# A change to a kernel

A Trainium2 kernel in Tile for eight cores. Each change is traced through the code before it is run; then its result is given, and at the end why.

## The inputs

From the reference program:

~~~python
kernel_name = 'mk_conv_seq_d2_conv_nchw512_r2_c874f6'
~~~

The reference program's inputs, by name, type and shape, before any split over the cores:

~~~text
x: bfloat16 [4, 256, 32, 32]
L0_conv_gn_w: bfloat16 [256]
L0_conv_gn_b: bfloat16 [256]
L0_conv_wq: bfloat16 [256, 256]
L0_conv_bq: bfloat16 [256]
L0_conv_wk: bfloat16 [256, 256]
L0_conv_bk: bfloat16 [256]
L0_conv_wv: bfloat16 [256, 256]
L0_conv_bv: bfloat16 [256]
L0_conv_wo: bfloat16 [256, 256]
L0_conv_bo: bfloat16 [256]
L1_conv_wb: bfloat16 [32, 256]
L1_conv_bb: bfloat16 [32]
L1_conv_wc: bfloat16 [32, 256]
L1_conv_bc: bfloat16 [32]
L1_conv_wd: bfloat16 [256, 256]
L1_conv_bd: bfloat16 [256]
L1_conv_alpha: bfloat16 [1]
L1_conv_beta: bfloat16 [1]
~~~

## The kernel

This version passes the check below.

~~~python
import numpy as np
import ml_dtypes
import concourse.tile as tile
from concourse import bass, mybir
from concourse.libnrt import PhysicalAddress, get_dma_mask_from_physical, logical_to_physical_core_id
BF = mybir.dt.bfloat16
F32 = mybir.dt.float32
AF = mybir.ActivationFunctionType
ALU = mybir.AluOpType
AX = mybir.AxisListType
ET = mybir.EngineType
EPS = 1e-5
def input_shard_spec():
    return {"x": (("core_a", "core_b"), None, None, None)}
def _phys(arm, rank):
    base = arm.logical - arm.logical % 8
    p = logical_to_physical_core_id(base + rank, arm.node_id_4, trn_type="TRN2")
    return PhysicalAddress.from_phys(p, node_id=arm.node_id_4), p
def kernel(tc, ins, outs):
    nc = tc.nc
    PE, ACT, DVE, POOL, SP = nc.tensor, nc.scalar, nc.vector, nc.gpsimd, nc.sync
    cst_np = np.concatenate(
        [np.eye(128), np.kron(np.eye(16), np.ones((8, 8))) / 8.0, (np.arange(128) % 64 == 32)[:, None] * np.ones((1, 2))],
        axis=1,
    ).astype(ml_dtypes.bfloat16)
    cst_d = nc.inline_tensor(cst_np, name="cst_c")
    with (
        tc.sbuf_pool(name="w", bufs=1) as wp,
        tc.sbuf_pool(name="work", bufs=2) as kp,
        tc.psum_pool(name="ps", bufs=2) as pp,
        tc.manual_schedule(engines={ET.PE, ET.Activation, ET.DVE, ET.SP, ET.Pool}),
    ):
        body(tc, nc, ins, outs[0], cst_d, wp, kp, pp, PE, ACT, DVE, POOL, SP)
def body(tc, nc, ins, out, cst_d, wp, kp, pp, PE, ACT, DVE, POOL, SP):
    def W(shape, dt, name):
        return wp.tile(list(shape), dt, name=name)
    def psT(shape=(128, 1024), dt=BF):
        return pp.tile(list(shape), dt, name="T", tag="T")
    def psO(shape=(128, 512), dt=F32):
        return pp.tile(list(shape), dt, name="O", tag="O")
    def psS():
        return pp.tile([128, 1024], F32, name="S", tag="S")
    x_sb = W([128, 2, 1024], BF, "x_sb")
    fcx = [W([128, 4, 128], BF, "fcx0"), W([128, 4, 128], BF, "fcx1")]
    fdx = [W([128, 4, 514], BF, "fdx0"), W([128, 4, 514], BF, "fdx1")]
    x1T = fdx[0][:, :, 258:514]
    x1To = fdx[1][:, :, 258:514]
    gA = W([128, 8, 2, 256], BF, "gA")
    gB = W([128, 8, 2, 256], BF, "gB")
    attT = W([128, 2, 2, 128], BF, "attT")
    cc_cm = tc.collective(
        replica_groups=[list(range(8))],
        shared_outs=[fcx[1][:], fdx[1][:], attT[:], gA[:], gB[:]],
        sems=18,
    )
    cc = cc_cm.__enter__()
    warm = W([128, 512], BF, "warm")
    DVE.memset(warm[:], 0.0)
    ACT.preload_act_table_set("natural_log_exp_and_others")
    xv = ins["x"][0].rearrange("(t p) h w -> p t (h w)", p=128)
    for t in range(2):
        for hh in range(2):
            SP.dma_start(out=x_sb[:, t, hh * 512 : hh * 512 + 512], in_=xv[:, t, hh * 512 : hh * 512 + 512])
    def wload(eng, name):
        t = W([128, 2, 256], BF, name)
        eng.dma_start(out=t[:], in_=ins[name][:, :].rearrange("(t p) c -> p t c", p=128))
        return t
    def row(ap):
        return ap.rearrange("(t p) -> t p", t=1)
    wk = wload(SP, "L0_conv_wk")
    wq = wload(SP, "L0_conv_wq")
    cst = W([128, 258], BF, "cst")
    SP.dma_start(out=cst[:], in_=cst_d[:, :])
    eye = cst[:, 0:128]
    va = W([6, 128], BF, "va")
    for i, n in enumerate(["L0_conv_gn_w", "L0_conv_gn_b", "L0_conv_bq"]):
        POOL.dma_start(out=va[2 * i : 2 * i + 2, :], in_=ins[n][:].rearrange("(t p) -> t p", p=128))
    vb = W([5, 128], BF, "vb")
    POOL.memset(vb[:], 0.0)
    POOL.dma_start(out=vb[0:1, 0:32], in_=row(ins["L1_conv_bb"][:]))
    for i, n in enumerate(["L0_conv_bv", "L1_conv_bd"]):
        POOL.dma_start(out=vb[2 * i + 1 : 2 * i + 3, :], in_=ins[n][:].rearrange("(t p) -> t p", p=128))
    wo = wload(SP, "L0_conv_wo")
    wv = wload(SP, "L0_conv_wv")
    bo_row = W([1, 256], BF, "bo_row")
    ab = W([1, 2], BF, "ab")
    SP.dma_start(out=bo_row[:], in_=row(ins["L0_conv_bo"][:]))
    SP.dma_start(out=ab[:, 0:1], in_=row(ins["L1_conv_alpha"][:]))
    SP.dma_start(out=ab[:, 1:2], in_=row(ins["L1_conv_beta"][:]))
    wd = wload(SP, "L1_conv_wd")
    wbc = W([64, 256], BF, "wbc")
    SP.dma_start(out=wbc[0:32, :], in_=ins["L1_conv_wb"][:, :])
    SP.dma_start(out=wbc[32:64, :], in_=ins["L1_conv_wc"][:, :])
    halfv = DVE.partition_id() % 2
    halfp = POOL.partition_id() % 2
    halft = PE.partition_id() % 2
    ones = W([1, 128], BF, "ones")
    DVE.memset(ones[:], 1.0)
    POOL.memset(fdx[0][:, :, 256:258], 1.0)
    wbT = W([128, 2, 2, 128], BF, "wbT")
    nmx = W([128, 4, 128], BF, "nmx")
    ind = W([128, 1], F32, "ind")
    ws = psS()
    for _ in range(8):
        PE.matmul(ws[:, 0:512], lhsT=warm[:, 0:128], rhs=warm[:], start=True, stop=True)
    grp = W([128, 128], F32, "grp")
    st = W([128, 4, 6], F32, "st")
    m0 = W([128, 2], F32, "m0")
    mv = W([128, 2, 2], F32, "mv")
    sa = W([128, 2], F32, "sa")
    junk = W([128, 512], BF, "junk")
    xT = W([128, 8, 256], BF, "xT")
    def sqm(m):
        DVE.scalar_tensor_tensor(out=m[:, 1:2], in0=m[:, 0:1], scalar=m[:, 0:1], in1=m[:, 1:2], op0=ALU.mult, op1=ALU.add)
    DVE.bn_stats(out=st[:, 0, :], in_=x_sb[:, 0, 0:512])
    ACT.activation(out=junk[:], in_=x_sb[:, 0, 512:1024], func=AF.Copy, scale=1.0 / 1024, accum_out=sa[:, 0:1])
    ACT.activation(out=junk[:], in_=x_sb[:, 0, 512:1024], func=AF.Square, scale=1.0 / 32, accum_out=sa[:, 1:2])
    DVE.bn_stats(out=st[:, 2, :], in_=x_sb[:, 1, 0:512])
    DVE.bn_aggr(out=m0[:], in_=st[:, 0, :])
    DVE.bn_stats(out=st[:, 3, :], in_=x_sb[:, 1, 512:1024])
    sqm(m0[:])
    DVE.bn_aggr(out=mv[:, 1, :], in_=st[:, 2:4, :].rearrange("p a b -> p (a b)"))
    DVE.scalar_tensor_tensor(out=mv[:, 0, :], in0=m0[:], scalar=0.5, in1=sa[:], op0=ALU.mult, op1=ALU.add)
    sqm(mv[:, 1, :])
    ACT.copy(out=grp[:], in_=cst[:, 128:256])
    MT = W([128, 2, 256], BF, "MT")
    MTs = [W([128, 256], BF, "MTs0"), W([128, 256], BF, "MTs1")]
    mps = psS()[:].rearrange("p (a b) -> p a b", a=2)
    for t in range(2):
        for o in range(2):
            PE.matmul(mps[:, t, 0:256], lhsT=wq[:, o, t * 128 : t * 128 + 128], rhs=wk[:, o, :], start=o == 0, stop=o == 1)
    ACT.mul(out=MT[:], in_=mps[:, :, 0:256], mul=1.0 / 16.0)
    gps = psO((128, 8))
    g4 = gps[:, 0:4].rearrange("p (a b) -> p a b", b=2)
    PE.matmul(gps[:, 0:4], lhsT=grp[:], rhs=mv[:].rearrange("p a b -> p (a b)"), start=True, stop=True)
    vps = psT((128, 16))
    PE.transpose(vps[:, 0:6], va[:], eye[0:6, 0:6])
    xtp = [psT(), None]
    def xtr(t):
        for b in range(8):
            PE.transpose(xtp[t][:, b * 128 : b * 128 + 128], x_sb[:, t, b * 128 : b * 128 + 128], eye)
    xtr(0)
    def wtr(w, tp):
        for o in range(2):
            for t in range(2):
                PE.transpose(tp[:, t, o * 128 : o * 128 + 128], w[:, o, t * 128 : t * 128 + 128], eye)
    wop = psO((128, 2, 256), BF)
    wtr(wo, wop)
    gm = W([128, 2], F32, "gm")
    var = W([128, 2], F32, "var")
    nm2 = W([128, 2], F32, "nm2")
    lv = W([128, 2], F32, "lv")
    rstd = W([128, 2], F32, "rstd")
    vc = W([128, 6], F32, "vc")
    vd = W([128, 5], F32, "vd")
    gw16 = W([128, 2], F32, "gw16")
    bq16 = W([128, 2], BF, "bq16")
    gbb = W([128, 2], BF, "gbb")
    DVE.tensor_copy(out=gm[:], in_=g4[:, :, 0])
    DVE.tensor_scalar(out=gw16[:], in0=vps[:, 0:2], scalar1=1.0 / 16, scalar2=None, op0=ALU.mult)
    DVE.scalar_tensor_tensor(out=nm2[:], in0=gm[:], scalar=-1.0, in1=gm[:], op0=ALU.mult, op1=ALU.mult)
    DVE.tensor_scalar(out=bq16[:], in0=vps[:, 4:6], scalar1=1.0 / 16, scalar2=None, op0=ALU.mult)
    DVE.scalar_tensor_tensor(out=var[:], in0=g4[:, :, 1], scalar=EPS, in1=nm2[:], op0=ALU.add, op1=ALU.add)
    DVE.tensor_copy(out=gbb[:], in_=vps[:, 2:4])
    DVE.tensor_copy(out=vc[:], in_=vps[:, 0:6])
    im = ACT.mul(out=MTs[0][:], in_=mps[:, 0, 0:256], mul=gw16[:, 0:1])
    ACT.activation(out=lv[:], in_=var[:], func=AF.Ln)
    ACT.activation(out=rstd[:], in_=lv[:], func=AF.Exp, scale=-0.5)
    im2 = DVE.tensor_scalar(out=MTs[1][:], in0=mps[:, 1, 0:256], scalar1=gw16[:, 1:2], scalar2=None, op0=ALU.mult)
    tc.declare_no_dep(im2.ins, im.ins, reason="separate PSUM banks")
    for t in range(2):
        cs = slice(t * 128, t * 128 + 128)
        for o in range(2):
            PE.matmul(gps[:, 4 + t : 5 + t], lhsT=wk[:, o, cs], rhs=bq16[:, o : o + 1], start=o == 0, stop=False)
        for o in range(2):
            PE.matmul(gps[:, 4 + t : 5 + t], lhsT=MT[:, o, cs], rhs=gbb[:, o : o + 1], start=False, stop=o == 1)
    POOL.tensor_copy(out=vb[0:1, 64:96], in_=vb[0:1, 0:32])
    POOL.memset(wbT[:], 0.0)
    POOL.memset(nmx[:], 0.0)
    POOL.tensor_copy(out=ind[:], in_=cst[:, 256:257])
    PE.transpose(vps[:, 6:11], vb[:], eye[0:5, 0:5])
    uw = W([128, 2], F32, "uw")
    DVE.tensor_copy(out=uw[:], in_=gps[:, 4:6])
    DVE.tensor_copy(out=vd[:], in_=vps[:, 6:11])
    xtp[1] = psT()
    xtr(1)
    woT = W([128, 2, 256], BF, "woT")
    ACT.copy(out=woT[:], in_=wop[:])
    z = W([128, 2, 512], BF, "z")
    def mkz(b):
        for t in range(2):
            DVE.tensor_scalar(
                out=z[:, t, b * 256 : b * 256 + 256], in0=x_sb[:, t, bass.ds(halfv * 512 + b * 256, 256)],
                scalar1=gm[:, t : t + 1], scalar2=rstd[:, t : t + 1], op0=ALU.subtract, op1=ALU.mult,
            )
    mkz(0)
    s = W([128, 2], F32, "s")
    us = W([128, 2], F32, "us")
    DVE.tensor_tensor(out=s[:], in0=rstd[:], in1=vc[:, 0:2], op=ALU.mult)
    DVE.tensor_tensor(out=us[:], in0=uw[:], in1=s[:], op=ALU.mult)
    u = [W([128, 512], BF, "u0"), W([128, 512], BF, "u1")]
    def mku(b):
        qs = slice(b * 256, b * 256 + 256)
        ups = [psO((128, 256)), psO((128, 256))]
        for k in range(2):
            for t in range(2):
                PE.matmul(ups[t][:], lhsT=MTs[k][:, t * 128 : t * 128 + 128], rhs=z[:, k, qs], start=k == 0, stop=k == 1)
        ACT.activation(out=u[0][:, qs], in_=ups[0][:], func=AF.Identity, scale=s[:, 0:1], bias=us[:, 0:1])
        DVE.tensor_scalar(out=u[1][:, qs], in0=ups[1][:], scalar1=uw[:, 1:2], scalar2=s[:, 1:2], op0=ALU.add, op1=ALU.mult)
    mku(0)
    mkz(1)
    M2 = W([128, 2, 256], BF, "M2")
    M2s = W([128, 2, 256], BF, "M2s")
    ps = psS()[:, 0:512].rearrange("p (a b) -> p a b", a=2)
    for t in range(2):
        for m in range(2):
            PE.matmul(ps[:, t, :], lhsT=wv[:, m, t * 128 : t * 128 + 128], rhs=woT[:, m, :], start=m == 0, stop=m == 1)
    ACT.copy(out=M2[:], in_=ps)
    for t in range(2):
        ACT.mul(out=M2s[:, t, :], in_=ps[:, t, :], mul=s[:, t : t + 1])
    tb = W([128, 2], F32, "tb")
    tbc = W([128, 4, 128], BF, "tbc")
    POOL.tensor_tensor(out=tb[:], in0=gm[:], in1=s[:], op=ALU.mult)
    POOL.tensor_tensor(out=tb[:], in0=vc[:, 2:4], in1=tb[:], op=ALU.subtract)
    for t in range(2):
        POOL.tensor_copy(out=tbc[:, t, :], in_=tb[:, t : t + 1].to_broadcast([128, 128]))
    for t in range(2):
        POOL.tensor_copy(out=tbc[:, 2 + t, :], in_=vd[:, 1 + t : 2 + t].to_broadcast([128, 128]))
    S = [None] * 4
    nm = [None] * 4
    P = [None] * 4
    l = [None] * 4
    r = [None] * 4
    pt = [None] * 4
    y0 = [None] * 4
    nh = [None] * 4
    fps = [None] * 4
    def sS(i, split=False):
        S[i] = psS()
        q = slice(i * 128, i * 128 + 128)
        if split:
            nh[i] = kp.tile([128, 3], F32, name="nh", bufs=4)
        for hh in range(2):
            ks = slice(hh * 512, hh * 512 + 512)
            for t in range(2):
                im = PE.matmul(S[i][:, ks], lhsT=u[t][:, q], rhs=x_sb[:, t, ks], start=t == 0, stop=t == 1)
                if split and hh:
                    tc.declare_no_dep(im.ins, ir.ins, reason="separate PSUM banks")
            if split:
                ir = DVE.tensor_reduce(out=nh[i][:, hh : hh + 1], in_=S[i][:, ks], axis=AX.X, op=ALU.max, negate=True)
        if split:
            mnh(i)
    def mx(i):
        nm[i] = kp.tile([128, 1], F32, name="nm", bufs=4)
        DVE.tensor_reduce(out=nm[i][:], in_=S[i][:], axis=AX.X, op=ALU.max, negate=True)
    def mnh(i):
        nm[i] = kp.tile([128, 1], F32, name="nm", bufs=4)
        DVE.tensor_tensor(out=nm[i][:], in0=nh[i][:, 0:1], in1=nh[i][:, 1:2], op=ALU.min)
    def ex(i):
        P[i] = kp.tile([128, 1024], BF, name="P")
        l[i] = kp.tile([128, 1], F32, name="l", bufs=4)
        ACT.activation(out=P[i][:], in_=S[i][:], func=AF.Exp, bias=nm[i][:, 0:1], accum_out=l[i][:])
    def rc(i):
        r[i] = kp.tile([128, 1], F32, name="r", bufs=4)
        DVE.reciprocal(out=r[i][:], in_=l[i][:])
    def sT(i):
        tp = psT()
        for j in range(8):
            PE.transpose(tp[:, j * 128 : j * 128 + 128], P[i][:, j * 128 : j * 128 + 128], eye)
        p2 = kp.tile([128, 1024], BF, name="pt")
        DVE.tensor_copy(out=p2[:], in_=tp[:])
        pt[i] = [p2[:, j * 128 : j * 128 + 128] for j in range(8)]
    def sPV(i, mid=None):
        o = psO((128, 2, 128))
        for ct in range(2):
            if ct and mid:
                mid()
            for j in range(8):
                PE.matmul(o[:, ct, :], lhsT=xT[:, j, ct * 128 : ct * 128 + 128], rhs=pt[i][j], start=j == 0, stop=j == 7)
        y0[i] = kp.tile([128, 2, 128], BF, name="y0")
        ACT.copy(out=y0[i][:], in_=o[:])
    def sX(i):
        o = psO((128, 256))
        for ct in range(2):
            PE.matmul(o[:], lhsT=y0[i][:, ct, :], rhs=M2s[:, ct, :], start=ct == 0, stop=ct == 1)
        DVE.scalar_tensor_tensor(out=x1T[:, i, :], in0=o[:], scalar=r[i][:, 0:1], in1=xres[:, i, :], op0=ALU.mult, op1=ALU.add)
    x1 = W([128, 2, 512], BF, "x1")
    fb = W([128, 512], BF, "fb")
    def sTr(i):
        tp = psT((128, 2, 128))
        for t in range(2):
            PE.transpose(tp[:, t, :], x1T[:, i, t * 128 : t * 128 + 128], eye)
        (DVE.tensor_copy if i % 2 else ACT.copy)(out=x1[:, :, i * 128 : i * 128 + 128], in_=tp[:])
    def sF(i):
        if i < 2:
            o = psS()
            fps[i] = [o[:, 0:128], o[:, 128:256], o[:, 512:768]]
        elif i == 2:
            o = psO()
            fps[i] = [o[:, 0:128], o[:, 128:256], o[:, 256:512]]
        else:
            o = psT((128, 512), F32)
            fps[i] = [psO((128, 128))[:], o[:, 128:256], o[:, 256:512]]
    def fmm(i, ks):
        q = slice(i * 128, i * 128 + 128)
        for k in ks:
            for t in range(2):
                if k < 2:
                    PE.matmul(fps[i][k], lhsT=wbT[:, t, 1 - k], rhs=x1[:, t, q], start=t == 0, stop=t == 1)
                else:
                    PE.matmul(fps[i][2], lhsT=x1[:, t, q], rhs=wdT[:, t, :], start=t == 0, stop=t == 1)
    evds = []
    def evc(i, eng=ACT):
        if eng is ACT:
            ACT.activation(out=fcx[0][:, i, :], in_=fps[i][0], func=AF.Identity, bias=ind[:, 0:1])
        else:
            DVE.tensor_scalar(out=fcx[0][:, i, :], in0=fps[i][0], scalar1=ind[:, 0:1], scalar2=None, op0=ALU.add)
    def evd(i):
        evds.append(ACT.copy(out=fdx[0][:, i, 0:256], in_=fps[i][2]))
    def evb(i, eng=ACT):
        dst = fb[:, i * 128 : i * 128 + 128]
        if eng is DVE:
            im = DVE.tensor_scalar(out=dst, in0=fps[i][1], scalar1=vd[:, 0:1], scalar2=None, op0=ALU.add)
            tc.declare_no_dep(im.ins, evds[i].ins, reason="separate PSUM banks")
        else:
            ACT.activation(out=dst, in_=fps[i][1], func=AF.Identity, bias=vd[:, 0:1])
    sS(0, True)
    ACT.copy(out=xT[:, :, 0:128], in_=xtp[0][:].rearrange("p (a b) -> p a b", b=128))
    mku(1)
    DVE.tensor_copy(out=xT[:, :, 128:256], in_=xtp[1][:].rearrange("p (a b) -> p a b", b=128))
    sS(1)
    ex(0)
    mx(1)
    c2p = psO((128, 260))
    PE.matmul(c2p[:, 256:258], lhsT=ones[:], rhs=ab[:], start=True, stop=True)
    PE.matmul(c2p[:, 0:256], lhsT=ones[:], rhs=bo_row[:], start=True, stop=False)
    for m in range(2):
        PE.matmul(c2p[:, 0:256], lhsT=tbc[:, 2 + m, :], rhs=woT[:, m, :], start=False, stop=False)
    for m in range(2):
        PE.matmul(c2p[:, 0:256], lhsT=tbc[:, m, :], rhs=M2[:, m, :], start=False, stop=m == 1)
    c2c = W([128, 260], F32, "c2c")
    abv = c2c[:, 256:258]
    ACT.copy(out=c2c[:, 0:258], in_=c2p[:, 0:258])
    abd = W([128, 2], F32, "abd")
    POOL.tensor_scalar(out=abd[:], in0=vd[:, 3:5], scalar1=abv[:, 0:1], scalar2=None, op0=ALU.mult)
    xres = W([128, 4, 256], F32, "xres")
    for i in range(4):
        POOL.tensor_tensor(out=xres[:, i, :], in0=xT[:, bass.ds(halfp * 4 + i, 1), :].rearrange("p a b -> p (a b)"), in1=c2c[:, 0:256], op=ALU.add)
    wdT = W([128, 2, 256], BF, "wdT")
    wdp = psO((128, 2, 256), BF)
    wtr(wd, wdp)
    rc(0)
    DVE.tensor_scalar(out=wdT[:], in0=wdp[:], scalar1=abv[:, 0:1], scalar2=None, op0=ALU.mult)
    sT(0)
    ex(1)
    sS(2)
    mx(2)
    rc(1)
    tp = psO((128, 2, 64), BF)
    for t in range(2):
        PE.transpose(tp[:, t, :], wbc[:, t * 128 : t * 128 + 128], eye[0:64, 0:64])
    for t in range(2):
        DVE.tensor_copy(
            out=wbT[:, t].rearrange("p a (r k) -> p a r k", r=2)[:, :, :, 0:32],
            in_=tp[:, t, :].rearrange("p (a r k) -> p a r k", a=2, r=1).to_broadcast([128, 2, 2, 32]),
        )
    sT(1)
    sS(3)
    ex(2)
    mx(3)
    rc(2)
    sPV(0)
    sT(2)
    sX(0)
    ex(3)
    rc(3)
    sPV(1)
    sTr(0)
    sT(3)
    sX(1)
    sPV(2)
    sPV(3, lambda: sX(2))
    sTr(1)
    sF(0)
    fmm(0, (0, 1, 2))
    evc(0)
    evd(0)
    sX(3)
    evb(0, DVE)
    sTr(2)
    sF(1)
    fmm(1, (0, 1, 2))
    evc(1)
    evb(1)
    evd(1)
    sTr(3)
    sF(2)
    fmm(2, (0, 1, 2))
    evc(2)
    evb(2)
    evd(2)
    sF(3)
    fmm(3, (0,))
    evc(3, DVE)
    A = psO((128, 256))
    def attn(k, i, first=False, last=False):
        PE.matmul(A[:], lhsT=fdx[k][:, i, bass.ds(halft * 128 + 258, 128)], rhs=fdx[k][:, i, 258:514], start=first, stop=last)
    S[0], S[1] = psS(), psS()
    nodep = []
    mt = [None]
    def s1(dst, i, hh, k0, k1, g):
        q = slice(i * 128, i * 128 + 128)
        rows = slice(64 * g, 64 * g + 64)
        return PE.matmul(dst, lhsT=fb[rows, q], rhs=fcx[hh][rows, k0:k1, :], start=True, stop=True, tile_position=(64 * g, 0))
    def s1h(i, hh, e):
        c = hh * 512 + e * 256
        return s1(S[i][:, c : c + 256], i, hh, 2 * e, 2 * e + 2, hh)
    def mxh(i, e, src, ax=AX.X):
        if e == 0:
            nh[i] = kp.tile([128, 3], F32, name="nh", bufs=4)
        return DVE.tensor_reduce(out=nh[i][:, e : e + 1], in_=src, axis=ax, op=ALU.max, negate=True)
    sq = {}
    def evs(i, e, src):
        sq[i, e] = kp.tile([128, 512], BF, name="sq", bufs=4)
        ACT.copy(out=sq[i, e][:], in_=src)
    def mxs(i, e):
        if e == 0:
            nh[i] = kp.tile([128, 3], F32, name="nh", bufs=4)
        jk = kp.tile([128, 512], BF, name="jk")
        DVE.tensor_scalar(
            out=jk[:], in0=sq[i, e][:], scalar1=-1.0, scalar2=3.0e38, op0=ALU.mult, op1=ALU.min, accum_out=nh[i][:, e : e + 1]
        )
    def mn2(i):
        DVE.tensor_tensor(out=nh[i][:, 0:1], in0=nh[i][:, 0:1], in1=nh[i][:, 2:3], op=ALU.min)
    def mnx(i):
        a, b = [nh[i][:, k : k + 1].rearrange("p (a b) -> p a b", b=1).to_broadcast([128, 2, 1]) for k in range(2)]
        DVE.tensor_tensor(out=nmx[:, i].rearrange("p (a b) -> p a b", b=64)[:, :, 32:33], in0=a, in1=b, op=ALU.min)
    def mtr(i):
        PE.transpose(mt[0][:, i, :], nmx[:, i, :], eye)
    def fbrow(i):
        q = slice(i * 128, i * 128 + 128)
        DVE.tensor_tensor(out=fb[:, q], in0=mt[0][:, i, :], in1=fb[:, q], op=ALU.add)
    def st(i):
        S[i] = S[i] if i < 2 else psS()
        q = slice(i * 128, i * 128 + 128)
        for k in range(4):
            for hh in range(2):
                rows = slice(64 * hh, 64 * hh + 64)
                PE.matmul(S[i][:, hh * 512 + k * 128 : hh * 512 + k * 128 + 128], lhsT=fcx[hh][rows, k, :], rhs=fb[rows, q], start=True, stop=True, tile_position=(64 * hh, 0))
    def expt(i, n):
        pt[i] = kp.tile([128, 1024], BF, name="pq", bufs=4)
        w = 1024 // n
        for h in range(n):
            ACT.activation(out=pt[i][:, h * w : h * w + w], in_=S[i][:, h * w : h * w + w], func=AF.Exp)
    G = [None] * 4
    def pv(i, j0=0, j1=8):
        if j0 == 0 and G[i] is None:
            G[i] = psT((128, 512), F32)[:] if i < 2 else psO()[:] if i == 2 else psS()[:, 0:512]
        for j in range(j0, j1):
            PE.matmul(G[i][:, 0:257], lhsT=pt[i][:, j * 128 : j * 128 + 128], rhs=fdx[j // 4][:, j % 4, 0:257], start=j == 0, stop=j == 7)
    for i in range(2):
        s1h(i, 0, 0)
    fmm(3, (1, 2))
    evd(3)
    evb(3)
    for i in range(2):
        nodep.append(mxh(i, 0, S[i][:, 0:256]))
    for arm in tc.SwitchCoreId([ET.Pool], n=256):
        rank = arm.logical % 8
        pa, p = _phys(arm, rank ^ 1)
        mask = get_dma_mask_from_physical(arm.pa.phys, p)
        for k, i in ((0, 0), (0, 1), (1, 0), (1, 1), (0, 2), (0, 3), (1, 2), (1, 3)):
            ex_t = (fcx, fdx)[k]
            cc.remote_dma(ex_t[1][:, i, :], ex_t[0][:, i, :], remote_sem=cc.sems[2 if k else i // 2], pid=pa.pnc, routing_id=pa.rid, dma_engine_mask=mask)
    for i in range(2):
        cc.wait_inc(cc.sems[i], 32, acquire=[fcx[1][:, 2 * i : 2 * i + 2, :]])
    cc.wait_inc(cc.sems[2], 64, acquire=[fdx[1][:]])
    for i in range(2):
        im = s1h(i, 1, 0)
        tc.declare_no_dep(im.ins, nodep[i].ins, reason="separate PSUM banks")
    for i in range(2):
        mxh(i, 2, S[i][:, 512:768])
        if i:
            mn2(0)
    S2 = [psT((128, 512), F32), psT((128, 512), F32)]
    for h in range(2):
        s1(S2[0][:, h * 256 : h * 256 + 256], 2, h, 0, 2, 0)
    evs(2, 0, S2[0][:])
    for i in range(4):
        attn(0, i, first=i == 0)
    for i in range(2):
        for hh in range(2):
            s1h(i, hh, 1)
    for h in range(2):
        s1(S2[1][:, h * 256 : h * 256 + 256], 2, h, 2, 4, 1)
    evs(2, 1, S2[1][:])
    S3 = psT((128, 512), F32)
    s1(S3[:], 3, 0, 0, 4, 0)
    evs(3, 0, S3[:])
    for i in range(4):
        attn(1, i, last=i == 3)
    x2 = W([128, 2, 512], F32, "x2")
    for g in range(2):
        for t in range(2):
            POOL.tensor_scalar(
                out=x2[:, t, g * 256 : g * 256 + 256], in0=x1[:, t, g * 256 : g * 256 + 256],
                scalar1=2.0, scalar2=abd[:, t : t + 1], op0=ALU.mult, op1=ALU.add,
            )
    E = W([128, 256], BF, "E")
    En = W([128, 256], BF, "En")
    la = W([128, 1], F32, "la")
    ra = W([128, 1], F32, "ra")
    mn = W([128, 1], F32, "mn")
    y = [None] * 4
    oT = [None] * 4
    def attx(i):
        t = psO((128, 256)) if i == 0 else psS() if i == 3 else psT((128, 256), F32)
        oT[i] = t[:, 0:256].rearrange("p (a b) -> p a b", a=2)
        for t in range(2):
            for dt in range(2):
                PE.matmul(
                    oT[i][:, t, :], lhsT=attT[:, t, dt, :],
                    rhs=x1[:, dt, i * 128 : i * 128 + 128], start=t == 0 and dt == 0, stop=False,
                )
    def mky(i):
        r[i] = kp.tile([128, 1], F32, name="r", bufs=4)
        y[i] = kp.tile([128, 256], BF, name="y", bufs=4)
        DVE.reciprocal(out=r[i][:], in_=G[i][:, 256:257])
        DVE.tensor_scalar(out=y[i][:], in0=G[i][:, 0:256], scalar1=r[i][:, 0:1], scalar2=None, op0=ALU.mult)
    def otr(i):
        for t in range(2):
            PE.matmul(oT[i][:, t, :], lhsT=y[i][:, t * 128 : t * 128 + 128], rhs=eye, start=False, stop=t == 1)
    def evo(i):
        h = slice((i % 2) * 128, (i % 2) * 128 + 128)
        DVE.scalar_tensor_tensor(
            out=(gA, gB)[i // 2][:, 0, :, h], in0=oT[i], scalar=1.0,
            in1=x2[:, :, i * 128 : i * 128 + 128], op0=ALU.mult, op1=ALU.add,
        )
    def late(i):
        return S[i][:].rearrange("p (h e n) -> p e h n", h=2, e=2)[:, 1]
    mxh(0, 1, late(0), AX.XY)
    mn2(1)
    mnx(0)
    mt[0] = psO((128, 4, 128), BF)
    mtr(0)
    mxh(1, 1, late(1), AX.XY)
    S[0] = psS()
    S[1] = psS()
    def dummy(t, n):
        for _ in range(n):
            PE.matmul(t[:, 0:512], lhsT=warm[:, 0:128], rhs=warm[:], start=True, stop=True)
    S3 = psT((128, 512), F32)
    s1(S3[:], 3, 1, 0, 4, 1)
    evs(3, 1, S3[:])
    fbrow(0)
    mnx(1)
    st(0)
    expt(0, 1)
    mtr(1)
    mxs(2, 0)
    mxs(2, 1)
    fbrow(1)
    mnx(2)
    dummy(S[1], 1)
    st(1)
    expt(1, 1)
    mtr(2)
    mxs(3, 0)
    DVE.tensor_reduce(out=mn[:], in_=A[:], axis=AX.X, op=ALU.min)
    ACT.activation(out=E[:], in_=A[:], func=AF.Exp, bias=mn[:, 0:1], scale=-1.0, accum_out=la[:])
    fbrow(2)
    mxs(3, 1)
    G[0] = psT((128, 512), F32)[:]
    dummy(G[0], 1)
    pv(0, 0, 4)
    mnx(3)
    mtr(3)
    st(2)
    expt(2, 1)
    fbrow(3)
    pv(0, 4, 8)
    DVE.reciprocal(out=ra[:], in_=la[:])
    DVE.tensor_scalar(out=En[:], in0=E[:], scalar1=ra[:, 0:1], scalar2=abv[:, 1:2], op0=ALU.mult, op1=ALU.mult)
    tp = psO((128, 2, 128), BF)
    for t in range(2):
        PE.transpose(tp[:, t, :], En[:, t * 128 : t * 128 + 128], eye)
    st(3)
    expt(3, 2)
    DVE.tensor_copy(out=attT[:, bass.ds(halfv, 1)], in_=tp[:].rearrange("p (u t) c -> p u t c", u=1))
    for arm in tc.SwitchCoreId([ET.Pool], n=256):
        rank = arm.logical % 8
        pa, p = _phys(arm, rank ^ 1)
        mask = get_dma_mask_from_physical(arm.pa.phys, p)
        cc.remote_dma(attT[:, rank % 2], attT[:, rank % 2], remote_sem=cc.sems[17], pid=pa.pnc, routing_id=pa.rid, dma_engine_mask=mask)
    cc.wait_inc(cc.sems[17], 16, acquire=[attT[:]])
    mky(0)
    pv(1)
    mky(1)
    attx(0)
    attx(1)
    otr(0)
    evo(0)
    pv(2, 0, 3)
    otr(1)
    evo(1)
    pv(2, 3, 8)
    mky(2)
    attx(2)
    pv(3, 0, 4)
    otr(2)
    evo(2)
    pv(3, 4, 8)
    mky(3)
    attx(3)
    otr(3)
    evo(3)
    ov = out[:, :, :, :].rearrange("b (t p) (f g h) w -> p t b f g (h w)", p=128, f=2, g=2)
    for arm in tc.SwitchCoreId([ET.Pool, ET.SP, ET.Activation], n=256):
        rank = arm.logical % 8
        if rank:
            pa, p = _phys(arm, 0)
            mask = get_dma_mask_from_physical(arm.pa.phys, p)
            for k, gt in enumerate([gA, gB]):
                cc.remote_dma(gt[:, rank], gt[:, 0], remote_sem=cc.sems[2 + 7 * k + rank], pid=pa.pnc, routing_id=pa.rid, dma_engine_mask=mask)
        else:
            n = 0
            for k, gt in enumerate([gA, gB]):
                for rr in (0, 1, 2, 4, 5, 6, 3, 7):
                    if rr:
                        inc = bin(get_dma_mask_from_physical(_phys(arm, rr)[1], arm.pa.phys)).count("1")
                        cc.wait_inc(cc.sems[2 + 7 * k + rr], inc, acquire=[gt[:, rr]])
                    (SP, ACT)[n % 2].dma_start(out=ov[:, :, rr // 2, rr % 2, k], in_=gt[:, rr])
                    n += 1
    cc_cm.__exit__(None, None, None)
~~~

## The check

Each version is built for the chip and then run in the instruction-level simulator with its race detector on. The run must end, and the outputs must be finite and agree with the reference within bounds. A version can fail by a data race, a semaphore race, a deadlock, NaN or inf, wrong values, a read of memory that it has not written, or a refusal by the build. The simulator fills memory that was never written with NaN and refuses most reads of bytes that still belong to an earlier tile. Tile gives a tile its slot at its first write; tiles of one tag take their slots in the order in which the code first writes them, while other ready work may be reordered; a deadlock over slots is found when the kernel is built. The race detector takes semaphore waits and drains, with what follows from them, as order. Queue order serves between TensorE's matmuls and transposes, except in the row-tile case below; on another engine it does not order a compute instruction's write after an earlier compute instruction's read, whatever the distance. It also counts as data races, when nothing orders them, two engines on one PSUM bank and 32-partition quadrant, reads included; two matmuls from different row tiles of one tiling mode into one bank and quadrant; and two Pool instructions in which different Q7 cores both read or both write the same 16 partitions, the cores being counted from each operand's start partition. A wait on an engine's compute instruction covers its earlier compute instructions. Most reads of SBUF or PSUM bytes last written under another tensor's name are refused, padding included.

## Change 1, to the kernel above

~~~diff
--- before.py
+++ after.py
@@ -75,33 +75,32 @@
     va = W([6, 128], BF, "va")
     for i, n in enumerate(["L0_conv_gn_w", "L0_conv_gn_b", "L0_conv_bq"]):
         POOL.dma_start(out=va[2 * i : 2 * i + 2, :], in_=ins[n][:].rearrange("(t p) -> t p", p=128))
-    vb = W([5, 128], BF, "vb")
+    vb = W([7, 128], BF, "vb")
     POOL.memset(vb[:], 0.0)
-    POOL.dma_start(out=vb[0:1, 0:32], in_=row(ins["L1_conv_bb"][:]))
-    for i, n in enumerate(["L0_conv_bv", "L1_conv_bd"]):
+    for i, n in enumerate(["L0_conv_bv", "L0_conv_bo", "L1_conv_bd"]):
         POOL.dma_start(out=vb[2 * i + 1 : 2 * i + 3, :], in_=ins[n][:].rearrange("(t p) -> t p", p=128))
     wo = wload(SP, "L0_conv_wo")
     wv = wload(SP, "L0_conv_wv")
-    bo_row = W([1, 256], BF, "bo_row")
-    ab = W([1, 2], BF, "ab")
-    SP.dma_start(out=bo_row[:], in_=row(ins["L0_conv_bo"][:]))
-    SP.dma_start(out=ab[:, 0:1], in_=row(ins["L1_conv_alpha"][:]))
-    SP.dma_start(out=ab[:, 1:2], in_=row(ins["L1_conv_beta"][:]))
     wd = wload(SP, "L1_conv_wd")
     wbc = W([64, 256], BF, "wbc")
     SP.dma_start(out=wbc[0:32, :], in_=ins["L1_conv_wb"][:, :])
     SP.dma_start(out=wbc[32:64, :], in_=ins["L1_conv_wc"][:, :])
+    ab = W([128, 2], BF, "ab")
+    for g in range(2):
+        SP.dma_start(out=vb[0:1, 64 * g : 64 * g + 32], in_=row(ins["L1_conv_bb"][:]))
+    SP.dma_start(out=ab[:, 0:1], in_=ins["L1_conv_alpha"][:].partition_broadcast(128))
+    SP.dma_start(out=ab[:, 1:2], in_=ins["L1_conv_beta"][:].partition_broadcast(128))
     halfv = DVE.partition_id() % 2
     halfp = POOL.partition_id() % 2
     halft = PE.partition_id() % 2
-    ones = W([1, 128], BF, "ones")
-    DVE.memset(ones[:], 1.0)
+    mhalf = W([128, 2], F32, "mhalf")
+    POOL.memset(mhalf[:], -0.5)
     POOL.memset(fdx[0][:, :, 256:258], 1.0)
     wbT = W([128, 2, 2, 128], BF, "wbT")
     nmx = W([128, 4, 128], BF, "nmx")
     ind = W([128, 1], F32, "ind")
     ws = psS()
-    for _ in range(8):
+    for _ in range(6):
         PE.matmul(ws[:, 0:512], lhsT=warm[:, 0:128], rhs=warm[:], start=True, stop=True)
     grp = W([128, 128], F32, "grp")
     st = W([128, 4, 6], F32, "st")
@@ -116,76 +115,58 @@
     ACT.activation(out=junk[:], in_=x_sb[:, 0, 512:1024], func=AF.Copy, scale=1.0 / 1024, accum_out=sa[:, 0:1])
     ACT.activation(out=junk[:], in_=x_sb[:, 0, 512:1024], func=AF.Square, scale=1.0 / 32, accum_out=sa[:, 1:2])
     DVE.bn_stats(out=st[:, 2, :], in_=x_sb[:, 1, 0:512])
+    DVE.bn_stats(out=st[:, 3, :], in_=x_sb[:, 1, 512:1024])
+    DVE.bn_aggr(out=mv[:, 1, :], in_=st[:, 2:4, :].rearrange("p a b -> p (a b)"))
     DVE.bn_aggr(out=m0[:], in_=st[:, 0, :])
-    DVE.bn_stats(out=st[:, 3, :], in_=x_sb[:, 1, 512:1024])
+    sqm(mv[:, 1, :])
     sqm(m0[:])
-    DVE.bn_aggr(out=mv[:, 1, :], in_=st[:, 2:4, :].rearrange("p a b -> p (a b)"))
     DVE.scalar_tensor_tensor(out=mv[:, 0, :], in0=m0[:], scalar=0.5, in1=sa[:], op0=ALU.mult, op1=ALU.add)
-    sqm(mv[:, 1, :])
     ACT.copy(out=grp[:], in_=cst[:, 128:256])
     MT = W([128, 2, 256], BF, "MT")
     MTs = [W([128, 256], BF, "MTs0"), W([128, 256], BF, "MTs1")]
     mps = psS()[:].rearrange("p (a b) -> p a b", a=2)
-    for t in range(2):
+    gps = psO((128, 8))
+    g4 = gps[:, 0:4].rearrange("p (a b) -> p a b", b=2)
+    vps = psT((128, 16))
+    xtp = [psT(), None]
+    def mmt(t):
         for o in range(2):
             PE.matmul(mps[:, t, 0:256], lhsT=wq[:, o, t * 128 : t * 128 + 128], rhs=wk[:, o, :], start=o == 0, stop=o == 1)
-    ACT.mul(out=MT[:], in_=mps[:, :, 0:256], mul=1.0 / 16.0)
-    gps = psO((128, 8))
-    g4 = gps[:, 0:4].rearrange("p (a b) -> p a b", b=2)
-    PE.matmul(gps[:, 0:4], lhsT=grp[:], rhs=mv[:].rearrange("p a b -> p (a b)"), start=True, stop=True)
-    vps = psT((128, 16))
-    PE.transpose(vps[:, 0:6], va[:], eye[0:6, 0:6])
-    xtp = [psT(), None]
     def xtr(t):
         for b in range(8):
             PE.transpose(xtp[t][:, b * 128 : b * 128 + 128], x_sb[:, t, b * 128 : b * 128 + 128], eye)
-    xtr(0)
     def wtr(w, tp):
         for o in range(2):
             for t in range(2):
                 PE.transpose(tp[:, t, o * 128 : o * 128 + 128], w[:, o, t * 128 : t * 128 + 128], eye)
+    mmt(0)
+    PE.matmul(gps[:, 0:4], lhsT=grp[:], rhs=mv[:].rearrange("p a b -> p (a b)"), start=True, stop=True)
+    mmt(1)
+    PE.transpose(vps[:, 0:6], va[:], eye[0:6, 0:6])
+    xtr(0)
     wop = psO((128, 2, 256), BF)
     wtr(wo, wop)
+    ACT.mul(out=MT[:], in_=mps[:, :, 0:256], mul=1.0 / 16.0)
     gm = W([128, 2], F32, "gm")
     var = W([128, 2], F32, "var")
     nm2 = W([128, 2], F32, "nm2")
-    lv = W([128, 2], F32, "lv")
     rstd = W([128, 2], F32, "rstd")
     vc = W([128, 6], F32, "vc")
-    vd = W([128, 5], F32, "vd")
+    vd = W([128, 7], F32, "vd")
     gw16 = W([128, 2], F32, "gw16")
     bq16 = W([128, 2], BF, "bq16")
     gbb = W([128, 2], BF, "gbb")
     DVE.tensor_copy(out=gm[:], in_=g4[:, :, 0])
+    DVE.scalar_tensor_tensor(out=nm2[:], in0=gm[:], scalar=-1.0, in1=gm[:], op0=ALU.mult, op1=ALU.mult)
+    DVE.scalar_tensor_tensor(out=var[:], in0=g4[:, :, 1], scalar=EPS, in1=nm2[:], op0=ALU.add, op1=ALU.add)
+    POOL.tensor_tensor(out=rstd[:], in0=var[:], in1=mhalf[:], op=ALU.pow)
     DVE.tensor_scalar(out=gw16[:], in0=vps[:, 0:2], scalar1=1.0 / 16, scalar2=None, op0=ALU.mult)
-    DVE.scalar_tensor_tensor(out=nm2[:], in0=gm[:], scalar=-1.0, in1=gm[:], op0=ALU.mult, op1=ALU.mult)
     DVE.tensor_scalar(out=bq16[:], in0=vps[:, 4:6], scalar1=1.0 / 16, scalar2=None, op0=ALU.mult)
-    DVE.scalar_tensor_tensor(out=var[:], in0=g4[:, :, 1], scalar=EPS, in1=nm2[:], op0=ALU.add, op1=ALU.add)
     DVE.tensor_copy(out=gbb[:], in_=vps[:, 2:4])
     DVE.tensor_copy(out=vc[:], in_=vps[:, 0:6])
     im = ACT.mul(out=MTs[0][:], in_=mps[:, 0, 0:256], mul=gw16[:, 0:1])
-    ACT.activation(out=lv[:], in_=var[:], func=AF.Ln)
-    ACT.activation(out=rstd[:], in_=lv[:], func=AF.Exp, scale=-0.5)
     im2 = DVE.tensor_scalar(out=MTs[1][:], in0=mps[:, 1, 0:256], scalar1=gw16[:, 1:2], scalar2=None, op0=ALU.mult)
     tc.declare_no_dep(im2.ins, im.ins, reason="separate PSUM banks")
-    for t in range(2):
-        cs = slice(t * 128, t * 128 + 128)
-        for o in range(2):
-            PE.matmul(gps[:, 4 + t : 5 + t], lhsT=wk[:, o, cs], rhs=bq16[:, o : o + 1], start=o == 0, stop=False)
-        for o in range(2):
-            PE.matmul(gps[:, 4 + t : 5 + t], lhsT=MT[:, o, cs], rhs=gbb[:, o : o + 1], start=False, stop=o == 1)
-    POOL.tensor_copy(out=vb[0:1, 64:96], in_=vb[0:1, 0:32])
-    POOL.memset(wbT[:], 0.0)
-    POOL.memset(nmx[:], 0.0)
-    POOL.tensor_copy(out=ind[:], in_=cst[:, 256:257])
-    PE.transpose(vps[:, 6:11], vb[:], eye[0:5, 0:5])
-    uw = W([128, 2], F32, "uw")
-    DVE.tensor_copy(out=uw[:], in_=gps[:, 4:6])
-    DVE.tensor_copy(out=vd[:], in_=vps[:, 6:11])
-    xtp[1] = psT()
-    xtr(1)
-    woT = W([128, 2, 256], BF, "woT")
-    ACT.copy(out=woT[:], in_=wop[:])
     z = W([128, 2, 512], BF, "z")
     def mkz(b):
         for t in range(2):
@@ -194,38 +175,53 @@
                 scalar1=gm[:, t : t + 1], scalar2=rstd[:, t : t + 1], op0=ALU.subtract, op1=ALU.mult,
             )
     mkz(0)
+    woT = W([128, 2, 256], BF, "woT")
+    ACT.copy(out=woT[:], in_=wop[:])
+    for t in range(2):
+        cs = slice(t * 128, t * 128 + 128)
+        for o in range(2):
+            PE.matmul(gps[:, 4 + t : 5 + t], lhsT=wk[:, o, cs], rhs=bq16[:, o : o + 1], start=o == 0, stop=False)
+        for o in range(2):
+            PE.matmul(gps[:, 4 + t : 5 + t], lhsT=MT[:, o, cs], rhs=gbb[:, o : o + 1], start=False, stop=o == 1)
+    uw = W([128, 2], F32, "uw")
     s = W([128, 2], F32, "s")
     us = W([128, 2], F32, "us")
     DVE.tensor_tensor(out=s[:], in0=rstd[:], in1=vc[:, 0:2], op=ALU.mult)
+    DVE.tensor_copy(out=uw[:], in_=gps[:, 4:6])
     DVE.tensor_tensor(out=us[:], in0=uw[:], in1=s[:], op=ALU.mult)
     u = [W([128, 512], BF, "u0"), W([128, 512], BF, "u1")]
-    def mku(b):
-        qs = slice(b * 256, b * 256 + 256)
+    def umm(b):
         ups = [psO((128, 256)), psO((128, 256))]
         for k in range(2):
             for t in range(2):
-                PE.matmul(ups[t][:], lhsT=MTs[k][:, t * 128 : t * 128 + 128], rhs=z[:, k, qs], start=k == 0, stop=k == 1)
+                PE.matmul(ups[t][:], lhsT=MTs[k][:, t * 128 : t * 128 + 128], rhs=z[:, k, b * 256 : b * 256 + 256], start=k == 0, stop=k == 1)
+        return ups
+    def uev(b, ups):
+        qs = slice(b * 256, b * 256 + 256)
         ACT.activation(out=u[0][:, qs], in_=ups[0][:], func=AF.Identity, scale=s[:, 0:1], bias=us[:, 0:1])
         DVE.tensor_scalar(out=u[1][:, qs], in0=ups[1][:], scalar1=uw[:, 1:2], scalar2=s[:, 1:2], op0=ALU.add, op1=ALU.mult)
-    mku(0)
+    uev(0, umm(0))
     mkz(1)
     M2 = W([128, 2, 256], BF, "M2")
+    M2f = W([128, 2, 256], F32, "M2f")
     M2s = W([128, 2, 256], BF, "M2s")
     ps = psS()[:, 0:512].rearrange("p (a b) -> p a b", a=2)
     for t in range(2):
         for m in range(2):
             PE.matmul(ps[:, t, :], lhsT=wv[:, m, t * 128 : t * 128 + 128], rhs=woT[:, m, :], start=m == 0, stop=m == 1)
-    ACT.copy(out=M2[:], in_=ps)
+    ACT.copy(out=M2f[:], in_=ps)
+    xtp[1] = psT()
+    xtr(1)
+    tb = W([128, 2], F32, "tb")
+    tbb = W([128, 2], BF, "tbb")
+    POOL.tensor_tensor(out=tb[:], in0=gm[:], in1=s[:], op=ALU.mult)
+    POOL.tensor_tensor(out=tbb[:], in0=vc[:, 2:4], in1=tb[:], op=ALU.subtract)
+    POOL.tensor_copy(out=M2[:], in_=M2f[:])
     for t in range(2):
-        ACT.mul(out=M2s[:, t, :], in_=ps[:, t, :], mul=s[:, t : t + 1])
-    tb = W([128, 2], F32, "tb")
-    tbc = W([128, 4, 128], BF, "tbc")
-    POOL.tensor_tensor(out=tb[:], in0=gm[:], in1=s[:], op=ALU.mult)
-    POOL.tensor_tensor(out=tb[:], in0=vc[:, 2:4], in1=tb[:], op=ALU.subtract)
-    for t in range(2):
-        POOL.tensor_copy(out=tbc[:, t, :], in_=tb[:, t : t + 1].to_broadcast([128, 128]))
-    for t in range(2):
-        POOL.tensor_copy(out=tbc[:, 2 + t, :], in_=vd[:, 1 + t : 2 + t].to_broadcast([128, 128]))
+        POOL.tensor_scalar(out=M2s[:, t, :], in0=M2f[:, t, :], scalar1=s[:, t : t + 1], scalar2=None, op0=ALU.mult)
+    abv = W([128, 2], F32, "abv")
+    POOL.tensor_copy(out=abv[:], in_=ab[:])
+    POOL.memset(wbT[:], 0.0)
     S = [None] * 4
     nm = [None] * 4
     P = [None] * 4
@@ -326,43 +322,50 @@
             ACT.activation(out=dst, in_=fps[i][1], func=AF.Identity, bias=vd[:, 0:1])
     sS(0, True)
     ACT.copy(out=xT[:, :, 0:128], in_=xtp[0][:].rearrange("p (a b) -> p a b", b=128))
-    mku(1)
-    DVE.tensor_copy(out=xT[:, :, 128:256], in_=xtp[1][:].rearrange("p (a b) -> p a b", b=128))
+    ups = umm(1)
+    uev(1, ups)
     sS(1)
     ex(0)
+    wt = psO((128, 1024), BF)
+    wtr(wd, wt[:, 0:512].rearrange("p (a b) -> p a b", a=2))
+    for t in range(2):
+        PE.transpose(wt[:, 512 + t * 64 : 576 + t * 64], wbc[:, t * 128 : t * 128 + 128], eye[0:64, 0:64])
+    PE.transpose(wt[:, 640:647], vb[:], eye[0:7, 0:7])
+    vdb = W([128, 4], BF, "vdb")
+    DVE.tensor_copy(out=vdb[:], in_=wt[:, 641:645])
+    DVE.tensor_copy(out=vd[:], in_=wt[:, 640:647])
     mx(1)
-    c2p = psO((128, 260))
-    PE.matmul(c2p[:, 256:258], lhsT=ones[:], rhs=ab[:], start=True, stop=True)
-    PE.matmul(c2p[:, 0:256], lhsT=ones[:], rhs=bo_row[:], start=True, stop=False)
+    c2p = psO((128, 256))
+    def bc(ap):
+        return ap.to_broadcast([128, 128])
     for m in range(2):
-        PE.matmul(c2p[:, 0:256], lhsT=tbc[:, 2 + m, :], rhs=woT[:, m, :], start=False, stop=False)
+        PE.matmul(c2p[:], lhsT=bc(vdb[:, m : m + 1]), rhs=woT[:, m, :], start=m == 0, stop=False)
     for m in range(2):
-        PE.matmul(c2p[:, 0:256], lhsT=tbc[:, m, :], rhs=M2[:, m, :], start=False, stop=m == 1)
-    c2c = W([128, 260], F32, "c2c")
-    abv = c2c[:, 256:258]
-    ACT.copy(out=c2c[:, 0:258], in_=c2p[:, 0:258])
+        PE.matmul(c2p[:], lhsT=bc(tbb[:, m : m + 1]), rhs=M2[:, m, :], start=False, stop=False)
+    for m in range(2):
+        PE.matmul(c2p[:, m * 128 : m * 128 + 128], lhsT=bc(vdb[:, 2 + m : 3 + m]), rhs=eye, start=False, stop=m == 1)
+    c2c = W([128, 256], F32, "c2c")
+    ACT.copy(out=c2c[:], in_=c2p[:])
     abd = W([128, 2], F32, "abd")
-    POOL.tensor_scalar(out=abd[:], in0=vd[:, 3:5], scalar1=abv[:, 0:1], scalar2=None, op0=ALU.mult)
+    POOL.tensor_scalar(out=abd[:], in0=vd[:, 5:7], scalar1=abv[:, 0:1], scalar2=None, op0=ALU.mult)
     xres = W([128, 4, 256], F32, "xres")
     for i in range(4):
-        POOL.tensor_tensor(out=xres[:, i, :], in0=xT[:, bass.ds(halfp * 4 + i, 1), :].rearrange("p a b -> p (a b)"), in1=c2c[:, 0:256], op=ALU.add)
+        POOL.tensor_tensor(out=xres[:, i, :], in0=xT[:, bass.ds(halfp * 4 + i, 1), :].rearrange("p a b -> p (a b)"), in1=c2c[:], op=ALU.add)
+    POOL.memset(nmx[:], 0.0)
+    POOL.tensor_copy(out=ind[:], in_=cst[:, 256:257])
+    DVE.tensor_copy(out=xT[:, :, 128:256], in_=xtp[1][:].rearrange("p (a b) -> p a b", b=128))
     wdT = W([128, 2, 256], BF, "wdT")
-    wdp = psO((128, 2, 256), BF)
-    wtr(wd, wdp)
     rc(0)
-    DVE.tensor_scalar(out=wdT[:], in0=wdp[:], scalar1=abv[:, 0:1], scalar2=None, op0=ALU.mult)
     sT(0)
     ex(1)
     sS(2)
     mx(2)
     rc(1)
-    tp = psO((128, 2, 64), BF)
-    for t in range(2):
-        PE.transpose(tp[:, t, :], wbc[:, t * 128 : t * 128 + 128], eye[0:64, 0:64])
+    DVE.tensor_scalar(out=wdT[:].rearrange("p a b -> p (a b)"), in0=wt[:, 0:512], scalar1=abv[:, 0:1], scalar2=None, op0=ALU.mult)
     for t in range(2):
         DVE.tensor_copy(
             out=wbT[:, t].rearrange("p a (r k) -> p a r k", r=2)[:, :, :, 0:32],
-            in_=tp[:, t, :].rearrange("p (a r k) -> p a r k", a=2, r=1).to_broadcast([128, 2, 2, 32]),
+            in_=wt[:, 512 + t * 64 : 576 + t * 64].rearrange("p (a r k) -> p a r k", a=2, r=1).to_broadcast([128, 2, 2, 32]),
         )
     sT(1)
     sS(3)
~~~

### Trace

1. The hunks, in order.
 - `vb` becomes [7,128]: row 0 bb, rows 1-2 bv, 3-4 bo, 5-6 bd. Row 0 is now filled by two SP DMAs at columns 0 and 64.
 - `bo_row` and `ones` go. `ab` becomes [128,2], filled by `partition_broadcast` DMAs. `mhalf` is new. Warm matmuls drop from 8 to 6.
 - The `bn_aggr`/`sqm` order changes. `mmt` is split around the `grp` matmul, and `MT` is evacuated later.
 - `rstd` comes from a Pool `pow`; `lv` goes.
 - The `uw` matmuls move after `mkz(0)`; `woT` is copied earlier; `mku` splits into `umm` and `uev`.
 - `M2f` (F32) is new; Pool makes `M2`, `M2s`, `tbb`, `abv`. `xtr(1)` moves after `ps`.
 - One O tile `wt` takes the wd, wbc and vb transposes. `vdb` is new. `c2p` is built from broadcast stationaries.
 - `nmx`/`ind` preparation moves, and the `xT[:, :, 128:256]` copy moves below `xres`.

2. `vb`. Is each byte written before `PE.transpose(wt[:, 640:647], vb[:], eye[0:7, 0:7])`? `POOL.memset(vb[:], 0.0)` covers all 7 rows. The loop has i=0 rows 1:3, i=1 rows 3:5, i=2 rows 5:7. Row 0 gets columns 0:32 (g=0) and 64:96 (g=1). The SP writes come after the memset in the trace, so the dependence is recorded. The result holds bb in column 640, bv in 641:643, bo in 643:645 and bd in 645:647. `vdb` takes 641:645 (bv, bo), and `vd[:, 5:7]` is bd. The numbers agree, and `vd[:, 0:1]` stays bb with the doubled pattern that the old Pool copy made.

3. The odd count of 7 in a 2-byte transpose. The Trainium skill's PSUM page says that such a transpose writes 2-byte slots in pairs and pairs a last lone slot with zero. Start 640 is even, so slot 647 becomes zero. No later line uses column 647, so no value is lost.

4. `ab` and `abv`. Both columns of `ab` are written on 128 partitions by DMA. `POOL.tensor_copy(out=abv[:], in_=ab[:])` makes the F32 copy before `abd`, `wdT` and `En` read it. Closed.

5. `POOL.tensor_tensor(out=rstd[:], in0=var[:], in1=mhalf[:], op=ALU.pow)`. All three operands are in SBUF, F32 [128,2], starting at partition 0. `mhalf` has its Pool memset earlier. The value is (var+EPS)^-0.5, as EPS was added in `var`. Whether `pow` exists on Pool is something the Trainium skill does not say; some doubt of a build refusal remains.

6. `gps` bank. `gps[:, 0:4]` is written with start, and DVE reads `g4`. Later `gps[:, 4:5]` with start=True clears the bits of the bank but not its data, and its own four matmuls follow before column 5 starts. `uw` is copied after both. Closed.

7. O-tag slots (2): gps, wop, ups(0) pair, ups(1) pair, wt, c2p, then `sPV(0)`. ups(0)a needs `uw` copied from gps, which precedes `umm(0)`. ups(0)b needs `ACT.copy(out=woT[:], in_=wop[:])`, also earlier. wt needs `uev(1)` on ACT, ahead of `ex(0)`. `sPV(0)` can take the slot of c2p, whose reader, the `c2c` copy on ACT, is earlier; the readers of wt, `vdb`, `vd`, `wdT`, `wbT`, all stand before `sPV(0)` as well. wt is 1024×2 = 2048 bytes, one bank. No cycle.

8. T and S tags. `xtp[1]` takes the slot of vps, whose last reader is the `vc` copy, earlier. `ps` follows ws, S[0] follows mps, S[1] follows ps once `M2f` is copied. Closed.

9. `c2p`. The first matmul (m=0, start) covers all 256 columns; two bv and two tbb matmuls add. Then `c2p[:, m * 128 : ...]` with bo broadcast as stationary and eye as moving gives bo[m*128+j] in every row, accumulated on set bits. No matmul over the left half alone has stop; for the hardware, the PSUM page says that last_mm has no observable effect. Stationary column step 0 lies in the weight-load range. Values agree with the old row sum.

10. `M2`/`M2s`. Pool reads `M2f` in SBUF, not PSUM, so the rule that GpSimd cannot touch PSUM is kept. `tbb` is written before `c2p`. `wbT` memset precedes the DVE copies into it; `nmx` and `ind` are written before `mnx(0)` and `evc(0)`.

11. `xT`. Who writes columns 128:256 before the first read? The writer of columns 0:128 is `ACT.copy(out=xT[:, :, 0:128], ...)` after `sS(0, True)`. The writer of 128:256 is `DVE.tensor_copy(out=xT[:, :, 128:256], in_=xtp[1]...)`. In the old text that stood right after `mku(1)`, ahead of `xres`. In the new text it stands after the `xres` loop, `POOL.memset(nmx[:], 0.0)` and the `ind` copy.
 The loop reads `in0=xT[:, bass.ds(halfp * 4 + i, 1), :].rearrange("p a b -> p (a b)")`, the full 256 columns of one block. For halfp=0: i=0 reads block 0, i=1 block 1, i=3 block 3; halfp=1 gives blocks 4 to 7. Each read includes columns 128:256.

12. Could the dependence tracker still put the copy first? Dependences come from accesses in traced order: a read traced before a write gives a write-after-read edge. So the DVE copy waits for the four Pool reads, never the reverse. `xT` is a bufs=1 tile of its own, and no other line writes its columns 128:256 earlier. The read therefore meets unwritten bytes on every schedule and every core.

13. Consequence of the read. The memory holds the NaN fill. The root is the read of unwritten bytes, met in Pool's first `xres` instruction, ahead of any output.

14. A hang around the moved copy? It waits for `xres`, which waits for `c2c` (ACT, after `ex(0)`), which waits for `c2p` (PE), which waits for `vdb` and Pool's `M2`. Those are earlier on their engines; no cycle precludes reaching the read.

15. Weighing: the `xT` read before its write is certain. The Pool `pow` is only a possible earlier refusal. The forecast is a failure by reading never-written memory, with its NaN as the alternative way of being reported.

Verdict before the run: it reads memory that it has not written, or goes out of bounds (chance of passing: 3 in 100).

### Result

The version read memory that it had not written, or went out of bounds.

~~~text
concourse.bass_interp.WorkerFailure: Worker process crashed during simulation: 1 (exit code 1), 2 (exit code 1), 3 (exit code 1), 4 (exit code 1), 5 (exit code 1), 6 (exit code 1), 7 (exit code 1), 8 (exit code 1)
Worker 1 raised RuntimeError: Attempt to read data for sbuf tensor xT_177 (id: 35) accessed memory that's partially uninitialized
(The other workers' errors are in this exception's `raised`, and on stderr.)
~~~

## Trying a fix

Step 11 found it: the unwritten part of `xT_177` is columns 128:256 of each block, read by Pool's `xres` loop, and the message shows workers 1 to 8 all stopping. A repair must put the DVE copy ahead of that loop; directly before it keeps the postponement past `mx(1)`.

~~~diff
--- before.py
+++ after.py
@@ -349,4 +349,5 @@
     abd = W([128, 2], F32, "abd")
     POOL.tensor_scalar(out=abd[:], in0=vd[:, 5:7], scalar1=abv[:, 0:1], scalar2=None, op0=ALU.mult)
+    DVE.tensor_copy(out=xT[:, :, 128:256], in_=xtp[1][:].rearrange("p (a b) -> p a b", b=128))
     xres = W([128, 4, 256], F32, "xres")
     for i in range(4):
@@ -354,5 +355,4 @@
     POOL.memset(nmx[:], 0.0)
     POOL.tensor_copy(out=ind[:], in_=cst[:, 256:257])
-    DVE.tensor_copy(out=xT[:, :, 128:256], in_=xtp[1][:].rearrange("p (a b) -> p a b", b=128))
     wdT = W([128, 2, 256], BF, "wdT")
     rc(0)
~~~

With the copy traced first, each `xres` read waits for a complete `xT`. The copy needs only `xtr(1)`, which stands earlier on PE, so no cycle forms, and no tile or slot is added. The run reached the simulator, so a refusal of the `pow` by the build is excluded. What remains is a fault hidden behind the stop, such as in `c2p` with its broadcast stationaries or in the shared `wt`; both look sound. Chance of passing: 87 in 100.

The patched version passed the check.

The run confirms that the moved line closes the fault and that no second fault that this check finds was hidden behind it; the patched version was not run on a chip. The patch cures it: the residual gets real data, and no wait beyond the true dependence is added. It gives up only the copy's place below the `xres` loop. Any place earlier on DVE after `xtr(1)`, such as before `mx(1)`, would supply the same order by the code.

## Why change 1 failed

The deciding rule is the check's refusal of bytes never written; the order comes from the code, where a write traced after a read waits for that read. Before the change the copy right after `mku(1)` stood ahead of the loop, so each Pool read waited for it. A chip would be harmed: `xres` would take whatever those SBUF bytes held, and `sX` adds it to `x1T`.

The trace in hindsight. The forecast was right. Steps 11 and 12 decided it. Step 13 puts Pool's first `xres` instruction as the place; the message gives only the tensor, so that is likely.

Step 5's doubt about `pow` on Pool is settled for this check: the build accepted it, and the patched version passed with it.

To carry over. When a copy that fills part of a tile is moved later, look up every read that touches the bytes it fills, by a slice or over the whole tile, between its old and new place; here it is a Pool read over all 256 columns.
